# A change to a kernel

A Trainium2 kernel in raw Bass. Each change is traced through the code before it is run; then its result is given, and at the end why.

## The inputs

From the reference program:

~~~python
kernel_name = 'mk_adaln_d1_jaxref_r4_93bb07'
~~~

The reference program's inputs, by name, type and shape:

~~~text
L0_attn_x: float32 [4, 1024, 256]
L0_attn_Wq: float32 [256, 256]
L0_attn_Wk: float32 [256, 256]
L0_attn_Wv: float32 [256, 256]
L0_attn_Wo: float32 [256, 256]
L0_ffn_gate_w: float32 [16, 256]
L0_ffn_w_gate: float32 [16, 256, 128]
L0_ffn_w_up: float32 [16, 256, 128]
L0_ffn_w_down: float32 [16, 128, 256]
L0_ffn_ws_gate: float32 [256, 128]
L0_ffn_ws_up: float32 [256, 128]
L0_ffn_ws_down: float32 [128, 256]
L0_c: float32 [4, 256]
L0_wmod: float32 [256, 1536]
~~~

## The kernel

This version passes the check below. Parts that the changes do not touch are left out, as marked.

~~~python
from contextlib import ExitStack
import concourse.bass as bass
from concourse import mybir
ALU = mybir.AluOpType
ACT = mybir.ActivationFunctionType
AX = mybir.AxisListType
F32 = mybir.dt.float32
BF16 = mybir.dt.bfloat16
I32 = mybir.dt.int32
U32 = mybir.dt.uint32
ds = bass.ds
SP, PE = mybir.EngineType.SP, mybir.EngineType.PE
P = 128
MASKED = -1e30
EPS = 1e-5
SATURATED = 16.6355
UNROLL = 4
SPARE = 2 * UNROLL
def bass_adaln_attention_moe(nc, x, wq, wk, wv, wo, gate_w, w_gate, w_up, w_down, ws_gate, ws_up,
                             ws_down, cond, w_mod, out):
    B, T, D = x.shape
    NE, _, M = w_gate.shape
    H, SINKS, WINDOW = 16, 4, 128
    DH = D // H
    SCALE = DH ** -0.5
    TOPK, ROUTE_SCALE = 2, 2.5
    C = D // P
    CH = H // C
    HG = H // 4
    TPB = T // P
    TILES = B * TPB
    GROUP = 4
    GPB = TPB // GROUP
    CAP = B * T // P + 1
    MAX_TILES = (B * T * TOPK - NE) // P + NE
    MAX_TILES += -MAX_TILES % UNROLL
    MIN_TILES = B * T * TOPK // P
    TABLE = MAX_TILES + UNROLL
    ROWS = (NE * CAP + SPARE) * P
    NB = B * SINKS
    DA = DH + 1
    DX = D + 2
    PAD = 2.0 ** 20
    NR = NE + 2 * M
    assert WINDOW == P and D == 2 * P and M == P and H * SINKS == 64
    with ExitStack() as ctx:
        def sb(name, shape, dt=F32):
            return ctx.enter_context(nc.sbuf_tensor(name, shape, dt))
        def sem(name):
            return ctx.enter_context(nc.semaphore(name))
        slots = nc.dram_tensor("slots", (ROWS, DX), F32, kind="Internal").ap()
        ys = nc.dram_tensor("ys", (TOPK * B * T + TABLE * P, D), F32, kind="Internal").ap()
        mod_rows_out = nc.dram_tensor("mod_rows_out", (B, 4 * D), F32, kind="Internal").ap()
        bank = [ctx.enter_context(nc.psum_tensor(f"bank{i}", [P, 512], F32)) for i in range(8)]
        ident = sb("ident", [P, P])
        ident_b = sb("ident_b", [P, P], BF16)
        before_b = sb("before_b", [P, P], BF16)
        ones_b = sb("ones_b", [P, P], BF16)
        causal_b = sb("causal_b", [P, P], BF16)
        small_mask_b = sb("small_mask_b", [NB, B * H * SINKS], BF16)
# ... lines 61 to 94 left out
        GA, SB_, CB, GB = range(4)
        NORMED = slice(0, 2), slice(2, TPB - 1), slice(TPB - 1, TPB)
# ... lines 97 to 99 left out
        def norm_no(b, n):
            return norms.index(f"{n}{b}") + 1
        PT_BANK = 6, 6, 4, 6, 5
# ... lines 103 to 145 left out
        sg = sb("sg", [P, UNROLL, M])
        act_sb = sb("act_sb", [P, UNROLL, M])
        act_t = sb("act_t", [P, UNROLL, P])
        logit = sb("logit", [P, TPB, NE])
        top_v = sb("top_v", [P, TPB, 8])
        top_i = sb("top_i", [P, TPB, 8], U32)
        top_if = sb("top_if", [P, GROUP, TOPK])
        hot = sb("hot", [P, TOPK, GROUP, NE])
        mask_b = sb("mask_b", [P, GROUP, NE], BF16)
        mask_sum = sb("mask_sum", [P, NE])
        counted_b = sb("counted_b", [P, 2, NE], BF16)
        place = sb("place", [P, GROUP, NE])
        at_place = sb("at_place", [P, TOPK, GROUP, NE])
        slot_f = sb("slot_f", [P, TOPK, GROUP])
        slot_i = sb("slot_i", [P, TOPK, TPB], I32)
        val_all = sb("val_all", [P, TOPK, TILES])
        e_neg = sb("e_neg", [P, TOPK * TILES])
        score = sb("score", [P, TOPK, TILES])
        total = sb("total", [P, TILES])
        w_tok = sb("w_tok", [P, TOPK * TILES])
        steps_no = sb("steps_no", [P, TABLE])
        row_no = sb("row_no", [P, CAP - 1])
        n_e = sb("n_e", [P, NE])
        over = sb("over", [P, NE, CAP - 1])
        nt_e = sb("nt_e", [P, NE])
        ones_row = sb("ones_row", [P, NE])
        end_e = sb("end_e", [P, NE])
        tile_e = sb("tile_e", [P, TABLE])
        jump = sb("jump", [1, NE])
        past = wmod_flat[:, 0:TABLE * NE].rearrange("p (t e) -> p t e", e=NE)
        past_jump = wmod_flat[0:1, TABLE * NE:2 * TABLE * NE].rearrange("p (t e) -> p t e", e=NE)
        past_rows = sb("past_rows", [1, TABLE])
        n_over = sb("n_over", [1, MAX_TILES // UNROLL])
        n_fours = sb("n_fours", [1, 1])
        tab = sb("tab", [1, 2 * TABLE], I32)
        misc = sb("misc", [1, NE + 1], I32)
        xt = p_flat[:, 0:UNROLL * DX].rearrange("p (k d) -> p k d", d=DX)
        pt_flat = pt_win[:].rearrange("p h n -> p (h n)")
        y_sb = pt_flat[:, 0:UNROLL * D].rearrange("p (k d) -> p k d", d=D)
        row_f = sb("row_f", [P, UNROLL])
        row_all = sb("row_all", [P, TABLE], I32)
        row_i = sb("row_i", [P, UNROLL], I32)
        QUAD = 4
        RING = NE * C * 2 * M // (QUAD * TOPK * D)
        got = w_gu[:].rearrange("p (t n d) -> p t n d", n=TOPK, d=D)
        names = """
        ld_cond ld_wmod ld_small ld_wqk ld_wv ld_ws ld_exp x_small pad_dmas
        const setup_t cond_ready mod_ps mod_rows mod_ready col_ps
        col_ready mod_out mod_in sm_gate_ps sm_gate_sb
        sm_veps sm_rs sm_xnr sm_chain sm_hr sm_proj sm_vps sm_kqr sm_vr sm_log sm_sub sm_exp sm_ptp sm_ptr
        sm_ops sm_or sm_otp sm_otr sm_out sm_done
        at_ch at_xn at_xnt at_h at_q at_k at_v at_qs at_ks at_vs at_log at_sub
        at_exp at_pt at_pts at_o at_on at_ot at_ots at_out at_x
        ln_ch ln_veps ln_rstd h_cent h_ready wsd_ready
        tr_ps tr_sb gu_ps tanh_ready act_ch act_ready aps_ready act_t_sb y_ps y_added lg_ready top_ch rt_ch masks rank_ps
        rank_read slots_ready
        cnt_ps tb tables row_copied waited_apart e_ready part_ready both_ready gated_ready out_ready saved
        """.split()
        S = {n: sem(n) for n in names}
        ld_x = [sem(f"ld_x{b}") for b in range(B)]
        (xt_in, ex_tr_ps, ex_ht, ex_gu_ps, ex_silu, ex_act_sb, ex_at_ps, ex_at_sb, ex_y_ps, ex_y_sb, row_ready,
         y_out, got_in) = [
            [sem(f"{n}{k}") for k in range(UNROLL)] for n in """
            xt_in ex_tr_ps ex_ht ex_gu_ps ex_silu ex_act_sb ex_at_ps ex_at_sb ex_y_ps ex_y_sb row_ready
            y_out got_in""".split()]
        scattered = [sem(f"scattered{j}") for j in range(0, TPB, 2)]
        def xcols(t):
            return xs[:, ds(t * D, D)]
        def mbc(b, kind, n=1):
            return mod_bc[:, ds(b * (4 * D) + kind * D, n * D)]
        class Chain:
            def __init__(self, eng, s, i=0, per=0, at=0):
                self.eng, self.s, self.i, self.per, self.n = eng, s, i, per, at
            def done(self, ins, alone=False):
                ins.then_inc(self.s, 1)
                self.n += 1
                wait = wait_apart if alone else type(self.eng).wait_ge
                wait(self.eng, self.s, self.i * self.per + self.n)
        def wait_apart(eng, s, value):
            eng.wait_ge(s, value)
            if not isinstance(value, int):
                eng.sem_inc(S["waited_apart"], 1)
        def pad_experts(eng, engine, first):
            rows = nc.values_load_multi_w_load_instructions(
                misc[0:1, first:first + NE // 2], (engine,), min_val=0, max_val=ROWS - P,
                skip_runtime_bounds_check_because="a count of at most all tokens, on its expert's first row")[1]
            for row in rows:
                eng.dma_start(slots[ds(row, P), :], pads[:]).then_inc(S["pad_dmas"], 16)
        def tile_count(eng):
            last4 = eng.value_load(misc[0:1, NE:NE + 1], min_val=MIN_TILES // UNROLL - 1,
                                   max_val=MAX_TILES // UNROLL - 1)
            return last4, eng.snap(last4 + 1)
        def table(engine, first, n, top):
            return nc.values_load_multi_w_load_instructions(
                tab[0:1, ds(first, n)], (engine,), min_val=0, max_val=top,
                skip_runtime_bounds_check_because="the experts' numbers and tiles are clamped where the table is made")[1]
# ... lines 242 to 292 left out
            def load(row, k):
                sp.dma_start(xt[:, k, :], slots[ds(row, P), :]).then_inc(xt_in[k], 16)
# ... lines 295 to 306 left out
            def load_rows(q):
                at = q % RING * QUAD
                sp.dma_start(got[:, at:at + QUAD, :, :],
                             ys[q * QUAD * TOPK * P:(q + 1) * QUAD * TOPK * P, :]
                             .rearrange("(t p n) d -> p t n d", t=QUAD, n=TOPK)).then_inc(got_in[q % RING], 16)
# ... lines 312 to 323 left out
        def _(pool):
# ... lines 325 to 357 left out
            c.done(pool.affine_select(out=before_b[:], in_=before_b[:], pattern=[[-1, P]], compare_op=ALU.is_ge,
                                      fill=1.0, base=0, channel_multiplier=1))
            c.done(pool.memset(ones_b[:], 1.0))
            c.done(pool.memset(v_aug[:], 1.0))
            c.done(pool.memset(counted_b[:], 0.0))
            c.done(pool.memset(pads[:], 0.0))
            c.done(pool.memset(pads[:, D:D + 1], PAD))
            c.done(pool.iota(token2[:], pattern=[[2 * P, TILES]], base=0, channel_multiplier=2,
                             allow_small_or_imprecise_dtypes=True))
            c.done(pool.iota(pad_row[:], pattern=[[P, TABLE]], base=TOPK * B * T, channel_multiplier=1,
                             allow_small_or_imprecise_dtypes=True))
            c.done(pool.memset(ones_row[:], 1.0))
            c.done(pool.iota(expert_no[:], pattern=[[1, NE]], base=0, channel_multiplier=0,
                             allow_small_or_imprecise_dtypes=True))
            c.done(pool.iota(expert_row[:], pattern=[[CAP * P, NE]], base=0, channel_multiplier=0,
                             allow_small_or_imprecise_dtypes=True))
            c.done(pool.iota(steps_no[:], pattern=[[1, TABLE]], base=0, channel_multiplier=0,
                             allow_small_or_imprecise_dtypes=True))
            c.done(pool.iota(row_no[:], pattern=[[P, CAP - 1]], base=0, channel_multiplier=0,
                             allow_small_or_imprecise_dtypes=True))
            assert c.n == N_CONST
            def rsqrt(b, n, r):
                pool.wait_ge(S["ln_veps"], norm_no(b, n))
                pool.tensor_tensor(rstd[:, r], veps[:, r], minus_half[:, r], ALU.pow).then_inc(S["ln_rstd"], 1)
            def scatter(j):
                for k in range(TOPK):
                    pool.indirect_dma_start(
                        out=slots, out_offset=bass.IndirectOffsetOnAxis(ap=slot_i[:, k, j:j + 1], axis=0),
                        in_=h_sb[:, j, :], in_offset=None).then_inc(scattered[j // 2], 16)
            def norms_ahead(b):
                pool.wait_ge(S["ln_veps"], norm_no(b, "a"))
                pool.tensor_tensor(at_rs[:, 1:2], at_rs[:, 0:1], minus_half[:, 0:1], ALU.pow)\
                    .then_inc(S["ln_rstd"], 1)
                rsqrt(b, 0, NORMED[0])
# ... lines 392 to 394 left out
            for b in range(B):
                rsqrt(b, 1, NORMED[1])
                if b > 0:
                    pool.wait_ge(S["slots_ready"], b * GPB)
                    scatter(GROUP)
                    scatter(GROUP + 1)
                    pool.wait_ge(S["y_ps"], b * TPB)
                pool.tensor_tensor(wsd_gated[:], wsd_sb[:], mbc(b, GB), ALU.mult).then_inc(S["wsd_ready"], 1)
                if b > 0:
                    scatter(GROUP + 2)
                    scatter(GROUP + 3)
                pool.wait_ge(S["slots_ready"], b * GPB + 1)
                scatter(0)
                if b + 1 < B:
# ... lines 409 to 412 left out
                scatter(3)
            pool.wait_ge(S["slots_ready"], B * GPB)
            for j in range(GROUP, TPB):
                scatter(j)
            pool.wait_ge(S["tables"], 2)
            last4, fours = tile_count(pool)
            def put(t, k, u, n):
                wait_apart(pool, row_ready[k], n * 2)
                if u is not None:
                    wait_apart(pool, y_out[k], u * 16)
                pool.tensor_copy(row_i[:, k:k + 1], row_all[:, ds(t, 1)]).then_inc(S["row_copied"], 1)
                wait_apart(pool, ex_y_sb[k], n)
                wait_apart(pool, S["row_copied"], t + 1)
                pool.indirect_dma_start(out=ys, out_offset=bass.IndirectOffsetOnAxis(ap=row_i[:, k:k + 1], axis=0),
                                        in_=y_sb[:, k, :], in_offset=None).then_inc(y_out[k], 16)
# ... lines 428 to 438 left out
        def _(act):
# ... lines 440 to 444 left out
            act.wait_ge(S["ld_cond"], 16)
            act.activation(cond_act[:], cond_in[:], ACT.Silu).then_inc(S["cond_ready"], 1)
            act.wait_ge(S["setup_t"], 1)
            copy(cond_t[:].rearrange("p c b -> p (c b)"), bank[0][:, 0:C * B]).then_inc(S["cond_ready"], 1)
# ... lines 449 to 457 left out
            def tanh(b, j):
                act.wait_ge(S["gu_ps"], b * TPB + j)
                act.activation(sg[:, (j - 1) % UNROLL, :], bank[1][:, NE:NE + M], ACT.Tanh, scale=0.5)\
                    .then_inc(S["tanh_ready"], 1)
            def act_copy(b, j):
                act.wait_ge(S["aps_ready"], b * TPB + j - 1)
                copy(act_t[:, (j - 2) % UNROLL, :], bank[2][:, 0:P]).then_inc(S["act_t_sb"], 1)
            def h_copy(b, j):
                act.wait_ge(S["tr_ps"], b * TPB + j + 1)
                copy(ht[:, j % UNROLL, :, :].rearrange("p c n -> p (c n)"), bank[0][:, 0:D]).then_inc(S["tr_sb"], 1)
            def at_exp(b, g):
                act.wait_ge(S["at_sub"], b * (HG + 1) + g + 1)
                if g == HG:
                    act.activation(p_sink[:], p_sink[:], ACT.Exp, scale=SCALE).then_inc(S["at_exp"], 1)
                    return
                for i in range(4):
                    h = 4 * g + i
                    last = act.activation(p_win[:, h, :], bank[4 + g % 2][:, i * P:(i + 1) * P], ACT.Exp, scale=SCALE,
                                          bias=less_max[:, h:h + 1])
                last.then_inc(S["at_exp"], 1)
            def at_probs(b, g):
                act.wait_ge(S["at_pt"], b * (HG + 1) + g + 1)
                if g < HG:
                    copy(pt_win[:, 4 * g:4 * g + 4, :].rearrange("p h n -> p (h n)"), bank[PT_BANK[g]][:])\
                        .then_inc(S["at_pts"], 1)
                else:
                    copy(pt_sink[:], bank[PT_BANK[g]][0:H * SINKS, 0:P]).then_inc(S["at_pts"], 1)
            def second_keys(b, heads):
                for i in heads:
                    last = act.activation(kt_bd[:, 1, i, :], bank[4][:, 2 * P:3 * P], ACT.Copy,
                                          scale=own_rows[:, i:i + 1])
                if i == CH - 1:
                    last.then_inc(S["at_qs"], 1)
# ... lines 491 to 498 left out
                    elif j == 2:
                        at_probs(b, 0)
                    elif j == 3:
                        at_probs(b, 1)
                    elif j == 4:
                        at_probs(b, 3)
                        at_probs(b, 4)
                    elif j == 5:
                        act.wait_ge(S["at_ot"], b + 1)
                        copy(o_t[:].rearrange("p c n -> p (c n)"), bank[6][:, 0:D]).then_inc(S["at_ots"], 1)
                    if b or j >= 2:
                        act_copy(b, j)
                    h_copy(b, j)
                    if j == 0:
                        second_keys(b, range(3, CH))
                        act.wait_ge(S["at_v"], b + 1)
                        copy(v_aug[:, :, 0:DH], bank[6][:, 0:D].rearrange("p (h s) -> p h s", s=DH))\
                            .then_inc(S["at_vs"], 1)
                    elif j == 1:
                        at_exp(b, 0)
                    elif j == 2:
                        at_exp(b, 1)
                        at_exp(b, 2)
                    elif j == 3:
                        at_exp(b, 3)
                        at_exp(b, 4)
                        at_probs(b, 2)
            tanh(B, 0)
            act_copy(B, 0)
            act_copy(B, 1)
            act.wait_ge(S["tables"], 1)
            pad_experts(act, mybir.EngineType.Activation, NE // 2)
            act.activation(e_neg[:], val_all[:].rearrange("p k t -> p (k t)"), ACT.Exp, scale=-1.0)\
                .then_inc(S["e_ready"], 1)
            act.wait_ge(S["tables"], 2)
            last4, fours = tile_count(act)
            def ex_h(k, n):
                act.wait_ge(ex_tr_ps[k], n)
                copy(ht[:, k, :, :].rearrange("p c n -> p (c n)"), bank[k % 2][:, 0:D]).then_inc(ex_ht[k], 1)
            def ex_s(k, n):
                act.wait_ge(ex_gu_ps[k], n)
                act.activation(sg[:, k, :], bank[2 + k % 2][:, 0:M], ACT.Silu).then_inc(ex_silu[k], 1)
            ex_h(0, 1)
            for k in range(UNROLL):
                ex_h((k + 1) % UNROLL, 1 if k < UNROLL - 1 else 2)
                ex_s(k, 1)
            with act.Fori(1, fours) as u:
                n = act.snap(u + 1)
                for k in range(UNROLL - 1):
                    ex_h(k + 1, n)
                    ex_s(k, n)
                ex_h(0, n + 1)
                ex_s(UNROLL - 1, n)
            for t in range(TILES):
                q, k = t // QUAD, t % (RING * QUAD)
                act.wait_ge(got_in[q % RING], 16 * (q // RING + 1))
                act.activation(got[:, k, 0, :], got[:, k, 0, :], ACT.Copy, scale=w_tok[:, t:t + 1])\
                    .then_inc(S["part_ready"], 1)
        @block.tensor
        def _(pe):
            mm = nc.tensor.matmul
            def transpose(o, i):
                n = i.shape[0]
                return nc.tensor.transpose(o, i, ident[0:n, 0:n])
            def at_tr(b):
                pe.wait_ge(S["at_xn"], b + 1)
                for k in range(C):
                    last = transpose(bank[7][:, k * P:(k + 1) * P], at_xn_sb[:, k * P:(k + 1) * P])
                last.then_inc(S["at_xnt"], 1)
# ... lines 568 to 574 left out
            for s in range(2 * C):
                for k in range(C):
                    last = mm(bank[2][:, s * B:(s + 1) * B], wmod_sb[:, k, s * P:(s + 1) * P], cond_t[:, k, :],
                              start=(k == 0), stop=(k == C - 1))
            last.then_inc(S["col_ps"], 1)
# ... lines 580 to 583 left out
            for n in (1, 2):
                for k in range(C):
                    last = mm(bank[4 + n][0:B, :], cond_t[:, k, :], wmod_sb[:, k, n * 2 * D:(n + 1) * 2 * D],
                              start=(k == 0), stop=(k == C - 1))
            last.then_inc(S["mod_ps"], 1)
# ... lines 589 to 593 left out
            for n, w in enumerate((wk_sb, wq_sb)):
                for c in range(C):
                    o = (n * C + c) * NB
                    for k in range(C):
                        last = mm(bank[1][:, o:o + NB], w[:, k, c * P:(c + 1) * P],
                                  sm_h[:, k, n, :, :].rearrange("p b i -> p (b i)"), start=(k == 0),
                                  stop=(k == C - 1))
# ... lines 601 to 603 left out
            for b in range(B):
                for k in range(C):
                    last = mm(bank[2 + b // 2][0:H * SINKS, (b % 2) * D:(b % 2 + 1) * D],
                              sm_hrep[:, (k * B + b) * H * SINKS:(k * B + b + 1) * H * SINKS], wv_sb[:, k, :],
                              start=(k == 0), stop=(k == C - 1))
            last.then_inc(S["sm_vps"], 1)
            pe.wait_ge(S["mod_ready"], 1)
            pe.wait_ge(S["const"], N_CONST)
            mm(bank[6][0:NB, 0:D], pick_rows[:], mod[:, 2 * D:3 * D], start=True, stop=True)\
                .then_inc(S["sm_gate_ps"], 1)
            pe.wait_ge(S["sm_kqr"], 1 + C)
            logits = bank[4][0:NB, 0:B * H * SINKS].rearrange("q (b h k) -> q b h k", b=B, h=H)
            mm(bank[4][0:NB, 0:B * H * SINKS], ident_b[0:NB, 0:NB], small_mask_b[:], start=True, stop=False,
               skip_group_check=True)
            for c in range(C):
                last = mm(logits.rearrange("q b (c i) k -> q c i b k", c=C)[:, c], sm_q_t[:, c, :],
                          sink_kt[:, c, :, :].rearrange("p i (b k) -> p i b k", b=B), start=False,
                          stop=(c == C - 1), skip_group_check=True)
            last.then_inc(S["sm_log"], 1)
            pe.wait_ge(S["sm_exp"], 1)
# ... lines 624 to 630 left out
            for b in range(B):
                last = mm(bank[6][0:NB, 0:H * DA], sm_pt[:, b, :], sink_v[:, b * H * DA:(b + 1) * H * DA],
                          start=(b == 0), stop=(b == B - 1))
            last.then_inc(S["sm_ops"], 1)
# ... lines 635 to 641 left out
            for k in range(C):
                last = mm(bank[7][0:NB, 0:D], sm_ot[:, k, :], wo_sb[:, k, :], start=(k == 0), stop=(k == C - 1))
            last.then_inc(S["sm_out"], 1)
            pe.wait_ge(S["ld_ws"], 48)
            def at_qkv(b):
                pe.wait_ge(S["at_h"], b * C + C)
                for w, c, o, s in ((wk_sb, 0, bank[5][:, 0:P], "at_k"), (wq_sb, 0, bank[4][:, 0:P], None),
                                   (wq_sb, 1, bank[4][:, P:2 * P], None), (wk_sb, 1, bank[4][:, 2 * P:3 * P], "at_q")):
                    for k in range(C):
                        last = mm(o, w[:, k, c * P:(c + 1) * P], at_ht[:, k, :], start=(k == 0), stop=(k == C - 1))
                    if s:
                        last.then_inc(S[s], 1)
                for k in range(C):
                    last = mm(bank[6][:, 0:D], at_ht[:, k, :], wv_sb[:, k, :], start=(k == 0), stop=(k == C - 1))
                last.then_inc(S["at_v"], 1)
            def at_sinks(b):
                pe.wait_ge(S["at_qs"], b * 2 + 1)
                for c in range(C):
                    last = mm(bank[7][:, c * CH * SINKS:(c + 1) * CH * SINKS], qt[:, c, :],
                              sink_kt[:, c, :, ds(b * SINKS, SINKS)], start=True, stop=True)
                last.then_inc(S["at_log"], 1)
            def at_logits(b, g):
                o = bank[4 + g % 2][:]
                if g >= 2:
                    pe.wait_ge(S["at_exp"], b * (HG + 1) + g - 1)
                if g == 0:
                    pe.wait_ge(S["at_ks"], b + 1)
                    pe.wait_ge(S["at_qs"], b * 2 + 2)
                mm(o, ident_b[:], causal_b[:].unsqueeze(1).to_broadcast([P, 4, P]), start=True, stop=False,
                   skip_group_check=True)
                c, i = divmod(4 * g, CH)
                mm(o, qt[:, c, :], kt_bd[:, c, i:i + 4, :].rearrange("p i n -> p (i n)"), start=False, stop=True,
                   skip_group_check=True).then_inc(S["at_log"], 1)
            def at_probs_t(b, g):
                (wait_apart if g == HG else type(pe).wait_ge)(pe, S["at_exp"], b * (HG + 1) + g + 1)
                if g in (1, 3):
                    pe.wait_ge(S["at_pts"], b * (HG + 1) + (g + 1) // 2)
                if g == HG:
                    transpose(bank[PT_BANK[g]][0:H * SINKS, 0:P], p_sink[:].rearrange("q h k -> q (h k)"))\
                        .then_inc(S["at_pt"], 1)
                    return
                for i in range(4):
                    last = transpose(bank[PT_BANK[g]][:, i * P:(i + 1) * P], p_win[:, 4 * g + i, :])
                last.then_inc(S["at_pt"], 1)
            def at_values(b):
                wait_apart(pe, S["at_pts"], b * (HG + 1) + HG + 1)
                mm(bank[7][:, 0:H * DA], pt_sink[:], sink_v[:, ds(b * (H * DA), H * DA)], start=True, stop=False,
                   skip_group_check=True)
                for h in range(H):
                    last = mm(bank[7][:, h * DA:(h + 1) * DA], pt_win[:, h, :], v_aug[:, h, :], start=False,
                              stop=(h == H - 1), skip_group_check=True)
                last.then_inc(S["at_o"], 1)
            def at_out_t(b):
                pe.wait_ge(S["at_on"], b + 1)
                for k in range(C):
                    last = transpose(bank[6][:, k * P:(k + 1) * P],
                                     o_n[:].rearrange("q h s -> q (h s)")[:, k * P:(k + 1) * P])
                last.then_inc(S["at_ot"], 1)
            def at_project(b):
                pe.wait_ge(S["at_ots"], b + 1)
                for k in range(C):
                    last = mm(bank[5][:, 0:D], o_t[:, k, :], wo_sb[:, k, :], start=(k == 0), stop=(k == C - 1))
                last.then_inc(S["at_out"], 1)
            def tr(b, j):
                pe.wait_ge(S["h_ready"], b * TPB + j + 1)
                for k in range(C):
                    last = transpose(bank[0][:, k * P:(k + 1) * P], h_sb[:, j, k * P:(k + 1) * P])
                last.then_inc(S["tr_ps"], 1)
            def gate_up(b, j, first=False):
                pe.wait_ge(S["tr_sb"], b * TPB + j)
                if not first or j >= 2:
                    pe.wait_ge(S["act_ready"], b * TPB + j - 1)
                    pe.wait_ge(S["lg_ready"], b * TPB + j - 1)
                for k in range(C):
                    last = mm(bank[1][:, 0:NR], ht[:, (j - 1) % UNROLL, k, :], w_route[:, k, :],
                              start=(k == 0), stop=(k == C - 1))
                last.then_inc(S["gu_ps"], 1)
            def act_tr(b, j, first=False):
                pe.wait_ge(S["act_ready"], b * TPB + j - 1)
                if not first or j >= 3:
                    pe.wait_ge(S["act_t_sb"], b * TPB + j - 2)
                transpose(bank[2][:, 0:P], act_sb[:, (j - 2) % UNROLL, :]).then_inc(S["aps_ready"], 1)
            def down(b, j, first=False):
                pe.wait_ge(S["act_t_sb"], b * TPB + j - 2)
                if j == 3:
                    pe.wait_ge(S["wsd_ready"], b + 1)
                if not first or j >= 4:
                    pe.wait_ge(S["y_added"], b * TPB + j - 3)
                if j == 2 or j == GROUP + 2:
                    pe.wait_ge(S["rank_read"], b * GPB + j // GROUP)
                mm(bank[3][:, 0:D], act_t[:, (j - 3) % UNROLL, :], wsd_gated[:], start=True, stop=True)\
                    .then_inc(S["y_ps"], 1)
            def rank(b, j):
                g = 1 if j == 1 else 0
                pe.wait_ge(S["masks"], b * GPB + 1 - g)
                pe.wait_ge(S["y_added"], b * TPB + j - 3)
                o = bank[3][:, D:D + GROUP * NE]
                mm(o, ones_b[:], counted_b[:, g, :].unsqueeze(1).to_broadcast([P, GROUP, NE]), start=True,
                   stop=False, skip_group_check=True)
                last = mm(o, before_b[:], mask_b[:].rearrange("p t e -> p (t e)"), start=False, stop=False,
                          skip_group_check=True)
                for i in range(GROUP - 1):
                    last = mm(bank[3][:, D + (i + 1) * NE:D + GROUP * NE], ones_b[:],
                              mask_b[:, i:i + 1, :].to_broadcast([P, GROUP - 1 - i, NE]), start=False,
                              stop=(i == GROUP - 2), skip_group_check=True)
                last.then_inc(S["rank_ps"], 1)
            for b in range(B):
# ... lines 749 to 757 left out
                        at_logits(b, 1)
                    elif j == 2:
                        at_logits(b, 2)
                        pe.wait_ge(S["at_vs"], b + 1)
                        at_probs_t(b, 0)
                    elif j == 3:
                        at_logits(b, 3)
                        at_probs_t(b, 1)
                    elif j == 4:
                        at_probs_t(b, 3)
                        at_probs_t(b, 4)
                    elif j == 5:
                        at_out_t(b)
                    if before or j >= 2:
                        act_tr(b, j, b == 0)
                    if (before and j == 1) or j == GROUP + 1:
                        rank(b, j)
                    if j == 5:
                        at_project(b)
                    elif j == TPB - 1 and b + 1 < B:
                        at_tr(b + 1)
                    tr(b, j)
                    if before or j >= 3:
                        down(b, j, b == 0)
                    if j == 3:
                        at_probs_t(b, 2)
                    elif j == 4:
                        at_values(b)
            gate_up(B, 0)
            act_tr(B, 0)
            down(B, 0)
            act_tr(B, 1)
            rank(B, 1)
            down(B, 1)
            down(B, 2)
            pe.wait_ge(S["rank_read"], B * GPB)
            pe.wait_ge(S["rt_ch"], RT_CH * GPB * B)
            mm(bank[0][:, 0:NE], ones_b[:], counted_b[:, 0, :], start=True, stop=True).then_inc(S["cnt_ps"], 1)
            pe.wait_ge(S["tables"], 2)
            pe.wait_ge(S["ld_exp"], 16 * (2 * C + 1))
            last4, fours = tile_count(pe)
            def ex_tr(k, n):
                pe.wait_ge(xt_in[k], n * 16)
                for c in range(C):
                    last = transpose(bank[k % 2][:, c * P:(c + 1) * P], xt[:, k, c * P:(c + 1) * P])
                last.then_inc(ex_tr_ps[k], 1)
            def ex_gu(k, e, n):
                pe.wait_ge(ex_ht[k], n)
                for c in range(C):
                    last = mm(bank[2 + k % 2][:, 0:2 * M], ht[:, k, c, :], w_gu[:, ds(e + c * NE * 2 * M, 2 * M)],
                              start=(c == 0), stop=(c == C - 1))
                last.then_inc(ex_gu_ps[k], 1)
            def ex_at(k, n):
                pe.wait_ge(ex_act_sb[k], n)
                transpose(bank[4 + k % 2][:, 0:P], act_sb[:, k, :]).then_inc(ex_at_ps[k], 1)
            def ex_dn(k, e, n):
                pe.wait_ge(ex_at_sb[k], n)
                mm(bank[6 + k % 2][:, 0:D], act_t[:, k, :], w_dn[:, ds(e, D)], start=True, stop=True)\
                    .then_inc(ex_y_ps[k], 1)
            e = table(PE, 0, UNROLL, (NE - 1) * 2 * M)
            ex_tr(0, 1)
            for k in range(UNROLL):
                ex_tr((k + 1) % UNROLL, 1 if k < UNROLL - 1 else 2)
                ex_gu(k, e[k], 1)
                if k >= 1:
                    ex_at(k - 1, 1)
                if k >= 2:
                    ex_dn(k - 2, e[k - 2], 1)
            with pe.Fori(1, fours) as u:
                e = table(PE, u * UNROLL - 2, UNROLL + 2, (NE - 1) * 2 * M)
                n = pe.snap(u + 1)
                for k in range(UNROLL):
# ... lines 830 to 838 left out
        def _(dve):
# ... lines 840 to 842 left out
            def at_norm(b, at):
                at.done(v.bn_stats(at_stats[:], xcols(b * TPB + TPB - 1)), alone=True)
                at.done(v.bn_aggr(at_mv[:], at_stats[:]))
                v.tensor_scalar(at_rs[:, 0:1], at_mv[:, 1:2], EPS, None, ALU.add).then_inc(S["ln_veps"], 1)
            def at_xn(b):
                dve.wait_ge(S["ln_rstd"], norm_no(b, "a"))
                v.tensor_scalar(at_xn_sb[:], xcols(b * TPB + TPB - 1), at_mv[:, 0:1], at_rs[:, 1:2], ALU.subtract,
                                ALU.mult).then_inc(S["at_xn"], 1)
            def at_modulate(b):
                dve.wait_ge(S["at_xnt"], b + 1)
                for k in range(C):
                    v.tensor_scalar(at_ht[:, k, :], bank[7][:, k * P:(k + 1) * P],
                                    mod_col[:, ds(b + (C + k) * B, 1)], mod_col[:, ds(b + k * B, 1)],
                                    ALU.mult, ALU.add).then_inc(S["at_h"], 1)
            def at_keys(b):
                dve.wait_ge(S["at_k"], b + 1)
                v.tensor_tensor(kt_bd[:, 0, :, :], bank[5][:, 0:P].unsqueeze(1).to_broadcast([P, CH, P]),
                                own_rows[:].unsqueeze(2).to_broadcast([P, CH, P]), ALU.mult).then_inc(S["at_ks"], 1)
            def at_sink_max(b, at):
                dve.wait_ge(S["at_log"], b * (HG + 1) + 1)
                at.done(v.tensor_reduce(m_sink[:], ls, AX.X, ALU.max))
            def at_less_max(b, g, at):
                dve.wait_ge(S["at_log"], b * (HG + 1) + g + 2)
                hs = slice(4 * g, 4 * g + 4)
                at.done(v.tensor_reduce(m_win[:, hs], lws[g], AX.X, ALU.max))
                at.done(v.tensor_tensor(m_all[:, hs], m_win[:, hs], m_sink[:, hs], ALU.max))
                v.tensor_scalar(less_max[:, hs], m_all[:, hs], -SCALE, None, ALU.mult).then_inc(S["at_sub"], 1)
            def at_sinks_less_max(b):
                v.tensor_tensor(p_sink[:], ls, m_all[:].unsqueeze(2).to_broadcast([P, H, SINKS]), ALU.subtract)\
                    .then_inc(S["at_sub"], 1)
            def at_normalise(b, at):
                dve.wait_ge(S["at_o"], b + 1)
                ob = bank[7][:, 0:H * DA].rearrange("q (h s) -> q h s", h=H)
                at.done(v.reciprocal(rden[:], ob[:, :, DH]))
                v.tensor_tensor(o_n[:], ob[:, :, 0:DH], rden[:].unsqueeze(2).to_broadcast([P, H, DH]), ALU.mult)\
                    .then_inc(S["at_on"], 1)
            def at_add(b, at):
                dve.wait_ge(S["at_out"], b + 1)
                at.done(v.tensor_tensor(o_g[:], bank[5][:, 0:D], mbc(b, GA), ALU.mult))
                tail = xcols(b * TPB + TPB - 1)
                v.tensor_tensor(tail, tail, o_g[:], ALU.add).then_inc(S["at_x"], 1)
# ... lines 884 to 895 left out
            def h_tile(b, j, first):
                dve.wait_ge(S["ln_rstd"], norm_no(b, 0 if j < 2 else 1 if j < TPB - 1 else 2))
                v.scalar_tensor_tensor(centred[:, j % 2, :], xcols(b * TPB + j), mv[:, j, 0:1], mbc(b, CB),
                                       ALU.subtract, ALU.mult).then_inc(S["h_cent"], 1)
                if not first:
                    dve.wait_ge(scattered[j // 2], b * (2 * 16 * TOPK))
                wait_apart(dve, S["h_cent"], b * TPB + j + 1)
                v.scalar_tensor_tensor(h_sb[:, j, 0:D], centred[:, j % 2, :], rstd[:, j:j + 1], mbc(b, SB_),
                                       ALU.mult, ALU.add).then_inc(S["h_ready"], 1)
            def activation(b, j):
                k = (j - 1) % TPB
                dve.wait_ge(S["tanh_ready"], b * TPB + j)
                v.scalar_tensor_tensor(act_sb[:, k % UNROLL, :], sg[:, k % UNROLL, :], 1.0, bank[1][:, NE + M:NR],
                                       ALU.add, ALU.mult).then_inc(S["act_ch"], 1)
                v.tensor_scalar(logit[:, k, :], bank[1][:, 0:NE], SATURATED, None, ALU.min)\
                    .then_inc(S["lg_ready"], 1)
                wait_apart(dve, S["act_ch"], b * TPB + j)
                v.scalar_tensor_tensor(act_sb[:, k % UNROLL, :], bank[1][:, NE:NE + M], 0.5,
                                       act_sb[:, k % UNROLL, :], ALU.mult, ALU.mult).then_inc(S["act_ready"], 1)
                wait_apart(dve, S["lg_ready"], b * TPB + j)
                v.max(top_v[:, k, :], logit[:, k, :]).then_inc(S["top_ch"], 1)
                wait_apart(dve, S["top_ch"], b * (2 * TPB) + 2 * j - 1)
                v.max_index(top_i[:, k, :], top_v[:, k, :], logit[:, k, :]).then_inc(S["top_ch"], 1)
            def add_y(b, j):
                dve.wait_ge(S["y_ps"], b * TPB + j - 2)
                x = xcols(b * TPB + j - 3)
                v.tensor_tensor(x, x, bank[3][:, 0:D], ALU.add).then_inc(S["y_added"], 1)
            def chosen(b, j):
                first = b * TPB + j - GROUP
                g = 1 if j == 0 else 0
                r = slice(g * GROUP, (g + 1) * GROUP)
                rt = Chain(dve, S["rt_ch"], b, GPB * RT_CH, -g * RT_CH)
                dve.wait_ge(S["top_ch"], b * (2 * TPB) + 2 * j)
                v.tensor_copy(val_all[:, :, ds(first, GROUP)], top_v[:, r, 0:TOPK].rearrange("p t k -> p k t"))\
                    .then_inc(S["rt_ch"], 1)
                rt.n += 1
                rt.done(v.tensor_copy(top_if[:], top_i[:, r, 0:TOPK]))
                for n in range(TOPK):
                    rt.done(v.tensor_tensor(hot[:, n, :, :], expert_no[:].unsqueeze(1).to_broadcast([P, GROUP, NE]),
                                            top_if[:, :, n:n + 1].to_broadcast([P, GROUP, NE]), ALU.is_equal))
                for col, src in ((D, token2[:, ds(first, GROUP)]), (D + 1, top_if[:, :, 0])):
                    v.tensor_copy(h_sb[:, r, col], src).then_inc(S["rt_ch"], 1)
                    rt.n += 1
                v.tensor_tensor(mask_b[:], hot[:, 0, :, :], hot[:, 1, :, :], ALU.add).then_inc(S["masks"], 1)
                dve.wait_ge(S["masks"], b * GPB + 1 - g)
                rt.done(v.tensor_reduce(mask_sum[:], mask_b[:].rearrange("p t e -> p e t"), AX.X, ALU.add))
                return rt
            def placed(b, j, rt):
                g = 1 if j == 1 else 0
                dve.wait_ge(S["rank_ps"], b * GPB + 1 - g)
                wait_apart(dve, S["y_ps"], b * TPB + j - 2)
                v.tensor_tensor(place[:], bank[3][:, D:D + GROUP * NE].rearrange("p (t e) -> p t e", e=NE),
                                expert_row[:].unsqueeze(1).to_broadcast([P, GROUP, NE]), ALU.add)\
                    .then_inc(S["rank_read"], 1)
                rt.done(v.tensor_tensor(counted_b[:, 1 - g, :], counted_b[:, g, :], mask_sum[:], ALU.add))
                dve.wait_ge(S["rank_read"], b * GPB + 1 - g)
                for n in range(TOPK):
                    rt.done(v.tensor_tensor(at_place[:, n, :, :], place[:], hot[:, n, :, :], ALU.mult))
                rt.done(v.tensor_reduce(slot_f[:], at_place[:], AX.X, ALU.add))
                r = slice(g * GROUP, (g + 1) * GROUP)
                v.tensor_copy(slot_i[:, :, r], slot_f[:]).then_inc(S["slots_ready"], 1)
            dve.wait_ge(S["ld_small"], 48 * B)
            ch = Chain(dve, S["sm_chain"])
            ch.done(v.bn_stats(sm_stats[:], sm_in))
            ch.done(v.bn_aggr(sm_mv[:], sm_stats[:]))
            v.tensor_scalar(sm_rstd[:, 0:1], sm_mv[:, 1:2], EPS, None, ALU.add).then_inc(S["sm_veps"], 1)
            dve.wait_ge(S["sm_rs"], 1)
            v.tensor_scalar(sm_xn, sm_in, sm_mv[:, 0:1], sm_rstd[:, 1:2], ALU.subtract, ALU.mult)\
                .then_inc(S["sm_xnr"], 1)
            dve.wait_ge(S["col_ps"], 1)
            v.tensor_copy(mod_col[:, 0:C * B], bank[2][:, 0:C * B]).then_inc(S["col_ready"], 1)
            v.tensor_scalar(mod_col[:, C * B:2 * C * B], bank[2][:, C * B:2 * C * B], 1.0, None, ALU.add)\
                .then_inc(S["col_ready"], 1)
            dve.wait_ge(S["col_ready"], 2)
            dve.wait_ge(S["setup_t"], 2)
            for k in range(C):
                view = bank[0][:, k * 2 * NB:(k + 1) * 2 * NB].rearrange("p (n b i) -> p n b i", n=2, b=B)
                for b in range(B):
                    v.tensor_scalar(sm_h[:, k, :, b, :], view[:, :, b, :],
                                    mod_col[:, (C + k) * B + b:(C + k) * B + b + 1],
                                    mod_col[:, k * B + b:k * B + b + 1], ALU.mult, ALU.add).then_inc(S["sm_hr"], 1)
            dve.wait_ge(S["sm_hr"], C * B)
            for k in range(C):
                rep = sm_hrep[:, k * B * H * SINKS:(k + 1) * B * H * SINKS]
                v.tensor_copy(rep.rearrange("p (b h i) -> p b h i", b=B, h=H),
                              sm_h[:, k, 0, :, :].unsqueeze(2).to_broadcast([P, B, H, SINKS]))\
                    .then_inc(S["sm_hr"], 1)
            dve.wait_ge(S["mod_ps"], 1)
            for n in (1, 2):
# ... lines 985 to 1042 left out
            for b in range(B):
                first = b == 0
                h_tile(b, 0, first)
                if not first:
                    add_y(b - 1, 7)
                    activation(b, 0)
                at_keys(b)
                if not first:
                    rt = chosen(b, 0)
                h_tile(b, 1, first)
                if not first:
                    add_y(b, 0)
                else:
                    dve.wait_ge(S["x_small"], 16 * B)
# ... lines 1057 to 1061 left out
                if not first:
                    placed(b, 1, rt)
                    add_y(b, 1)
                at_less_max(b, 1, at)
                activation(b, 2)
                at_less_max(b, 2, at)
                h_tile(b, 3, first)
                if not first:
                    add_y(b, 2)
                activation(b, 3)
                at_less_max(b, 3, at)
                at_sinks_less_max(b)
                h_tile(b, 4, first)
                add_y(b, 3)
                activation(b, 4)
                rt = chosen(b, 4)
                h_tile(b, 5, first)
                add_y(b, 4)
                at_normalise(b, at)
                activation(b, 5)
                h_tile(b, 6, first)
                at_add(b, at)
                placed(b, 5, rt)
                add_y(b, 5)
                activation(b, 6)
                if b + 1 < B:
                    dve.wait_ge(ld_x[b + 1], 16)
                    at_norm(b + 1, at)
                    norm_stats(b + 1, 0, ln)
                dve.wait_ge(S["at_x"], b + 1)
                norm_stats(b, 2, ln)
                if b + 1 < B:
                    at_xn(b + 1)
                h_tile(b, 7, first)
                add_y(b, 6)
                if b + 1 < B:
                    at_modulate(b + 1)
                activation(b, 7)
                if b + 1 < B:
                    norm_stats(b + 1, 1, ln)
            add_y(B - 1, 7)
            activation(B, 0)
            add_y(B, 0)
            rt = chosen(B, 0)
            placed(B, 1, rt)
            add_y(B, 1)
            add_y(B, 2)
            dve.wait_ge(S["cnt_ps"], 1)
            dve.wait_ge(S["slots_ready"], B * GPB)
            tb = Chain(dve, S["tb"])
            tb.done(v.tensor_copy(n_e[:], bank[0][:, 0:NE]))
            v.tensor_tensor(misc[:, 0:NE], n_e[0:1, :], expert_row[0:1, :], ALU.add).then_inc(S["tables"], 1)
            tb.done(v.tensor_tensor(over[:], n_e[:].unsqueeze(2).to_broadcast([P, NE, CAP - 1]),
                                    row_no[:].unsqueeze(1).to_broadcast([P, NE, CAP - 1]), ALU.is_gt))
            tb.done(v.tensor_reduce(nt_e[:], over[:], AX.X, ALU.add))
            tb.done(v.tensor_tensor_scan(end_e[:], ones_row[:], nt_e[:], 0.0, ALU.mult, ALU.add))
            tb.done(v.tensor_scalar(jump[:], nt_e[0:1, :], -float(P), float(CAP * P), ALU.mult, ALU.add))
            tb.done(v.tensor_tensor(past, steps_no[:].unsqueeze(2).to_broadcast([P, TABLE, NE]),
                                    end_e[:].unsqueeze(1).to_broadcast([P, TABLE, NE]), ALU.is_ge))
            tb.done(v.tensor_tensor(past_jump, past[0:1, :, :], jump[:].unsqueeze(1).to_broadcast([1, TABLE, NE]),
                                    ALU.mult))
            tb.done(v.tensor_reduce(past_rows[:], past_jump, AX.X, ALU.add))
            tb.done(v.tensor_reduce(tile_e[:], past, AX.X, ALU.add))
            tb.done(v.tensor_tensor(n_over[:], end_e[0:1, NE - 1:NE].to_broadcast([1, MAX_TILES // UNROLL]),
                                    steps_no[0:1, 0:MAX_TILES:UNROLL], ALU.is_gt))
            tb.done(v.tensor_scalar(tile_e[:], tile_e[:], float(NE - 1), None, ALU.min))
            tb.done(v.tensor_reduce(n_fours[:], n_over[:], AX.X, ALU.add))
            tb.done(v.tensor_scalar(tab[:, 0:TABLE], tile_e[0:1, :], float(2 * M), None, ALU.mult))
            tb.done(v.scalar_tensor_tensor(tab[:, TABLE:2 * TABLE], steps_no[0:1, :], float(P), past_rows[:], ALU.mult,
                                           ALU.add))
            v.tensor_scalar(misc[:, NE:NE + 1], n_fours[:], -1.0, None, ALU.add).then_inc(S["tables"], 1)
            dve.wait_ge(S["e_ready"], 1)
            sc = score[:].rearrange("p k t -> p (k t)")
            tb.done(v.tensor_scalar(e_neg[:], e_neg[:], 1.0, None, ALU.add))
            tb.done(v.reciprocal(sc, e_neg[:]))
            tb.done(v.tensor_tensor(total[:], score[:, 0, :], score[:, 1, :], ALU.add))
            tb.done(v.tensor_scalar(total[:], total[:], 1e-20, None, ALU.add))
            tb.done(v.reciprocal(total[:], total[:]))
            for n in range(TOPK):
                tb.done(v.scalar_tensor_tensor(w_tok[:, n * TILES:(n + 1) * TILES], score[:, n, :], ROUTE_SCALE,
                                              total[:], ALU.mult, ALU.mult))
            dve.wait_ge(S["tables"], 2)
            last4, fours = tile_count(dve)
            def ex_act(k, n):
                dve.wait_ge(ex_silu[k], n)
                v.tensor_tensor(act_sb[:, k, :], bank[2 + k % 2][:, M:2 * M], sg[:, k, :], ALU.mult)\
                    .then_inc(ex_act_sb[k], 1)
            def ex_at(k, n):
                dve.wait_ge(ex_at_ps[k], n)
                v.tensor_copy(act_t[:, k, :], bank[4 + k % 2][:, 0:P]).then_inc(ex_at_sb[k], 1)
            def ex_y(k, n, stored):
                dve.wait_ge(ex_y_ps[k], n)
                if stored is not None:
                    dve.wait_ge(y_out[k], stored * 16)
                v.tensor_copy(y_sb[:, k, :], bank[6 + k % 2][:, 0:D]).then_inc(ex_y_sb[k], 1)
            def rows(t, k, n):
                dve.wait_ge(xt_in[k], n * 16)
                v.scalar_tensor_tensor(row_f[:, k:k + 1], xt[:, k, D + 1:DX], tile_e[:, ds(t, 1)],
                                       xt[:, k, D:D + 1], ALU.not_equal, ALU.add).then_inc(row_ready[k], 1)
                wait_apart(dve, row_ready[k], n * 2 - 1)
                v.tensor_tensor(row_all[:, ds(t, 1)], row_f[:, k:k + 1], pad_row[:, ds(t, 1)], ALU.min)\
                    .then_inc(row_ready[k], 1)
            for t in range(2 * UNROLL):
                k, n = t % UNROLL, t // UNROLL + 1
                rows(t, k, n)
                ex_act(k, n)
                if t >= 1:
                    ex_at((t - 1) % UNROLL, (t - 1) // UNROLL + 1)
                if t >= 2:
                    ex_y((t - 2) % UNROLL, (t - 2) // UNROLL + 1, 1 if t - 2 >= UNROLL else None)
            with dve.Fori(2, fours) as u:
                n = dve.snap(u + 1)
                for k in range(UNROLL):
                    rows(u * UNROLL + k, k, n)
                    ex_act(k, n)
                    ex_at((k - 1) % UNROLL, n if k >= 1 else u)
                    ex_y((k - 2) % UNROLL, n if k >= 2 else u, u if k >= 2 else u - 1)
            ex_at(UNROLL - 1, fours)
            ex_y(UNROLL - 2, fours, last4)
            ex_y(UNROLL - 1, fours, last4)
            for t in range(TILES):
                k = t % (RING * QUAD)
                dve.wait_ge(S["part_ready"], t + 1)
                v.scalar_tensor_tensor(got[:, k, 1, :], got[:, k, 1, :], w_tok[:, t + TILES:t + TILES + 1],
                                       got[:, k, 0, :], ALU.mult, ALU.add).then_inc(S["both_ready"], 1)
                dve.wait_ge(S["both_ready"], t + 1)
                v.tensor_tensor(got[:, k, 0, :], got[:, k, 1, :], mbc(t // TPB, GB), ALU.mult)\
                    .then_inc(S["gated_ready"], 1)
N_CONST = 31
RT_CH = 11
_INS = ["L0_attn_x", "L0_attn_Wq", "L0_attn_Wk", "L0_attn_Wv", "L0_attn_Wo", "L0_ffn_gate_w", "L0_ffn_w_gate",
        "L0_ffn_w_up", "L0_ffn_w_down", "L0_ffn_ws_gate", "L0_ffn_ws_up", "L0_ffn_ws_down", "L0_c", "L0_wmod"]
_OUTS = [((4, 1024, 256), "float32")]
def kernel(**inputs):
    import numpy as _np
    import concourse.bacc as _bacc
    from concourse import mybir as _mybir
    from concourse.bass_utils import run_bass_kernel_spmd as _run
    nc = _bacc.Bacc("TRN2", target_bir_lowering=False, num_devices=1)
    arrays, args = {}, []
    for name in _INS:
        a = _np.ascontiguousarray(inputs[name])
        arrays[f"in_{name}_dram"] = a
        args.append(nc.dram_tensor(f"in_{name}_dram", a.shape, _mybir.dt.from_np(a.dtype), kind="ExternalInput").ap())
    for i, (shape, dtype) in enumerate(_OUTS):
        dt = _mybir.dt.from_np(_np.dtype(dtype))
        args.append(nc.dram_tensor(f"out_{i}_dram", shape, dt, kind="ExternalOutput").ap())
    bass_adaln_attention_moe(nc, *args)
    r = _run(nc, [arrays], core_ids=[0])
    got = tuple(r.results[0][f"out_{i}_dram"] for i in range(len(_OUTS)))
    return got[0]
~~~

## The check

Each version is built for the chip and then run in the instruction-level simulator with its race detector on. The run must end, and the outputs must be finite and agree with the reference within bounds. A version can fail by a data race, a semaphore race, a deadlock, NaN or inf, wrong values, a read of memory that it has not written, or a refusal by the build. The simulator fills memory that was never written with NaN and refuses most reads of bytes that still belong to an earlier tile.

## Change 1, to the kernel above

~~~diff
--- before.py
+++ after.py
@@ -177,6 +177,7 @@
         past_rows = sb("past_rows", [1, TABLE])
         n_over = sb("n_over", [1, MAX_TILES // UNROLL])
         n_fours = sb("n_fours", [1, 1])
+        silu_first = sb("silu_first", [1, 1])
         tab = sb("tab", [1, 2 * TABLE], I32)
         misc = sb("misc", [1, NE + 1], I32)
         xt = p_flat[:, 0:UNROLL * DX].rearrange("p (k d) -> p k d", d=DX)
@@ -530,6 +531,7 @@
             pad_experts(act, mybir.EngineType.Activation, NE // 2)
             act.activation(e_neg[:], val_all[:].rearrange("p k t -> p (k t)"), ACT.Exp, scale=-1.0)\
                 .then_inc(S["e_ready"], 1)
+            act.activation(silu_first[:], ones_row[0:1, 0:1], ACT.Silu)
             act.wait_ge(S["tables"], 2)
             last4, fours = tile_count(act)
             def ex_h(k, n):
@@ -789,10 +791,9 @@
             act_tr(B, 1)
             rank(B, 1)
             down(B, 1)
+            pe.wait_ge(S["rt_ch"], RT_CH * GPB * B - AFTER_COUNTED)
+            mm(bank[0][:, 0:NE], ones_b[:], counted_b[:, 0, :], start=True, stop=True).then_inc(S["cnt_ps"], 1)
             down(B, 2)
-            pe.wait_ge(S["rank_read"], B * GPB)
-            pe.wait_ge(S["rt_ch"], RT_CH * GPB * B)
-            mm(bank[0][:, 0:NE], ones_b[:], counted_b[:, 0, :], start=True, stop=True).then_inc(S["cnt_ps"], 1)
             pe.wait_ge(S["tables"], 2)
             pe.wait_ge(S["ld_exp"], 16 * (2 * C + 1))
             last4, fours = tile_count(pe)
@@ -942,12 +943,12 @@
                 return rt
             def placed(b, j, rt):
                 g = 1 if j == 1 else 0
+                rt.done(v.tensor_tensor(counted_b[:, 1 - g, :], counted_b[:, g, :], mask_sum[:], ALU.add))
                 dve.wait_ge(S["rank_ps"], b * GPB + 1 - g)
                 wait_apart(dve, S["y_ps"], b * TPB + j - 2)
                 v.tensor_tensor(place[:], bank[3][:, D:D + GROUP * NE].rearrange("p (t e) -> p t e", e=NE),
                                 expert_row[:].unsqueeze(1).to_broadcast([P, GROUP, NE]), ALU.add)\
                     .then_inc(S["rank_read"], 1)
-                rt.done(v.tensor_tensor(counted_b[:, 1 - g, :], counted_b[:, g, :], mask_sum[:], ALU.add))
                 dve.wait_ge(S["rank_read"], b * GPB + 1 - g)
                 for n in range(TOPK):
                     rt.done(v.tensor_tensor(at_place[:, n, :, :], place[:], hot[:, n, :, :], ALU.mult))
@@ -1104,13 +1105,12 @@
             add_y(B, 0)
             rt = chosen(B, 0)
             placed(B, 1, rt)
-            add_y(B, 1)
-            add_y(B, 2)
             dve.wait_ge(S["cnt_ps"], 1)
             dve.wait_ge(S["slots_ready"], B * GPB)
             tb = Chain(dve, S["tb"])
             tb.done(v.tensor_copy(n_e[:], bank[0][:, 0:NE]))
             v.tensor_tensor(misc[:, 0:NE], n_e[0:1, :], expert_row[0:1, :], ALU.add).then_inc(S["tables"], 1)
+            add_y(B, 1)
             tb.done(v.tensor_tensor(over[:], n_e[:].unsqueeze(2).to_broadcast([P, NE, CAP - 1]),
                                     row_no[:].unsqueeze(1).to_broadcast([P, NE, CAP - 1]), ALU.is_gt))
             tb.done(v.tensor_reduce(nt_e[:], over[:], AX.X, ALU.add))
@@ -1130,6 +1130,7 @@
             tb.done(v.scalar_tensor_tensor(tab[:, TABLE:2 * TABLE], steps_no[0:1, :], float(P), past_rows[:], ALU.mult,
                                            ALU.add))
             v.tensor_scalar(misc[:, NE:NE + 1], n_fours[:], -1.0, None, ALU.add).then_inc(S["tables"], 1)
+            add_y(B, 2)
             dve.wait_ge(S["e_ready"], 1)
             sc = score[:].rearrange("p k t -> p (k t)")
             tb.done(v.tensor_scalar(e_neg[:], e_neg[:], 1.0, None, ALU.add))
@@ -1189,6 +1190,7 @@
                     .then_inc(S["gated_ready"], 1)
 N_CONST = 31
 RT_CH = 11
+AFTER_COUNTED = 3
 _INS = ["L0_attn_x", "L0_attn_Wq", "L0_attn_Wk", "L0_attn_Wv", "L0_attn_Wo", "L0_ffn_gate_w", "L0_ffn_w_gate",
         "L0_ffn_w_up", "L0_ffn_w_down", "L0_ffn_ws_gate", "L0_ffn_ws_up", "L0_ffn_ws_down", "L0_c", "L0_wmod"]
 _OUTS = [((4, 1024, 256), "float32")]
~~~

### Trace

1. Hunks in order.
 - New SBUF tile `silu_first`, [1, 1] F32.
 - ACT gains a Silu of `ones_row[0:1, 0:1]` into it, after the `e_neg` Exp.
 - PE moves the count matmul (bank 0) ahead of `down(B, 2)`. Its wait becomes `rt_ch` at RT_CH·GPB·B − AFTER_COUNTED, and the `rank_read` wait before it goes.
 - `placed` adds into `counted_b` before the `rank_ps` wait.
 - DVE moves `add_y(B, 1)` behind the first `tables` increment and `add_y(B, 2)` behind the second.
 - `AFTER_COUNTED = 3`.

2. Silu. Is `ones_row` written? Pool's `memset(ones_row[:], 1.0)` sits inside the waited const chain. DVE later uses `expert_row`, made after it in that chain, to produce `tables` 1, which ACT waits for. DVE's own const wait is not printed. No instruction reads `silu_first`, and an fp32 SBUF activation is legal. The growth is 4 bytes before padding. Closed.

3. The `rt_ch` count. B=4, TPB=8, GPB=2, so the total is 88.
 - In each group `chosen` gives val 1, top_if 2, hot 3–4, two copies 5–6, mask_sum 7.
 - `placed` gives counted 8, at_place 9–10, slot_f 11.
 - The last group starts at 77, so the new wait is 85 = 77 + 8, exactly the `counted_b` add. The mask_sum `done` already waited for 84, and at_place is issued only after DVE's wait for 85, so no other increment can meet it.

4. The early `counted_b` write. Can PE still be reading the target slice?
 - With g=0 slice 1 is written, whose last reader was the preceding g=1 `rank`. DVE waited for that `rank_ps` in the preceding `placed`.
 - With g=1 slice 0 is written, last read by the g=0 `rank`, waited for likewise.
 - The current `rank` reads slice g, which this add only reads. `mask_sum` was waited for in `chosen`. Closed.

5. Count matmul in bank 0. The last `tr(3, 7)` result is copied by ACT, which raises `tr_sb` to 32, and `gate_up(B, 0)` waits for 32. The matmul reads slice 0, written with g=1. DVE reads bank 0 after `cnt_ps`. `down(B, 2)` has its own wait: j=2 gives `rank_read` 8+0, so the removed wait is still met there.

6. Is there a cycle? `down(B, 2)` needs `y_added` 31, from `add_y(B, 1)`, which follows `cnt_ps` on DVE. The count matmul precedes `down(B, 2)` on PE and needs only 85. `placed(B, 1)` needs `y_ps` 31, from `down(B, 1)`, also earlier. `add_y(B, 2)` needs `y_ps` 32, and PE issues `down(B, 2)` before its `tables` 2 wait. No cycle.

7. Bank 3 between the two moved adds. `add_y(B, 1)` reads after `y_ps` 31; the next PE write is `down(B, 2)`, held by `y_added` 31. That pair is ordered.

8. What follows `down(B, 2)` in bank 3? `ex_gu(1, ...)` writes `bank[2 + k % 2][:, 0:2 * M]`, bank 3, columns 0–255, exactly the columns that `add_y(B, 2)` reads as `bank[3][:, 0:D]`. Formerly `tables` 2 was raised after that read in DVE order. Now the read follows `tables` 2, so PE's wait for 2 no longer covers it.

9. Does another wait cover it? PE issues ex_tr(0), ex_tr(1), ex_gu(0), ex_tr(2), ex_gu(1), ex_at(0).
 - `ex_gu(1)` needs `ex_ht[1]`, from ACT's `ex_h(1, 1)`, which needs `ex_tr_ps[1]`, which needs `xt_in[1]`, from SP's load.
 - ACT itself only waited for `tables` 2.
 - The first DVE signal behind `add_y(B, 2)` that PE waits for is `ex_act_sb[0]`, in `ex_at(0)`, after `ex_gu(1)`.
 - `y_added` is waited for at most at 31 in the printed PE code. SP's waits before its loads are left out.

10. The Trainium skill's PSUM page says engines sharing a bank and quadrant need a semaphore between them, since the hardware does not arbitrate. Load latency may keep the two apart in time, but that is no ordering. The remaining adds touch `xs` tiles 30 and 31; their final reader is not printed.

11. Weighing: counts, waits and the count matmul hold. The expected fault is DVE's `add_y(B, 2)` read of bank 3 unordered against PE's first `ex_gu(1)` write there; only an unseen SP wait could order it. The forecast is a data race.

Verdict before the run: it fails with a data race (chance of passing: 14 in 100).

### Result

The version failed with a data race.

~~~text
PsumBankConflict: PSUM bank conflict (core 0): PE WRITE(bank3) and the earlier DVE READ(bank3) both use PSUM bank 3, partitions 0-31, and nothing orders them: the earlier instruction is DVE instruction #601 and engine PE is only synchronized with DVE instructions through #600.
Prior Instruction I-3689 : DVE TensorTensor wait:S[y_ps]>=32 out=[dt.float32@xs_set+7936:[[8192, 128], [1, 256]]] in=[dt.float32@xs_set+7936:[[8192, 128], [1, 256]], dt.float32@bank3_set:[[512, 128], [1, 256]]] op=AluOpType.add  update:S[y_added]++1
Current Instruction I-2350 :  PE Matmult out=[dt.float32@bank3_set:[[512, 128], [1, 256]]] in=[dt.float32@w_gu_set:R[PE_tmp_2348][[8192, 128], [1, 256]], dt.float32@ht_set+256:[[1024, 128], [1, 128]]] start_tensor_calc=True stop_tensor_calc=False tile_size=(128, 128) tile_position=(0, 0) 
~~~

## Trying a fix

Steps 8 and 9 found this fault. I-3689, DVE #601 with `y_ps` >= 32, is `add_y(B, 2)`; I-2350 is a PE `ex_gu` write to bank 3. PE is synchronized only through #600, the `tables` 2 write. PE must wait for `y_added` at `B * TPB`, that is 32.

~~~diff
--- before.py
+++ after.py
@@ -797,4 +797,5 @@
             pe.wait_ge(S["tables"], 2)
             pe.wait_ge(S["ld_exp"], 16 * (2 * C + 1))
+            pe.wait_ge(S["y_added"], B * TPB)
             last4, fours = tile_count(pe)
             def ex_tr(k, n):
~~~

`add_y(B, 2)` raises `y_added` to 32, its last value, so the wait counts every increment and none can race with it. PE then orders every expert matmul after the bank 3 read. No cycle arises: that add needs `y_ps` 32 from `down(B, 2)`, issued before the wait. What remains is a second fault hidden behind the first, most likely in left-out lines that read the last `xs` tiles; `gated_ready` follows both adds on DVE, so that is unlikely. Chance of passing: 91 in 100.

The patched version passed the check.

The run confirms that a PE wait for `y_added` at 32 orders the bank 3 pair and ends the run without deadlock; the patched version was not run on a chip. The patch cures the fault and keeps every move of change 1. It also holds `ex_tr(0, 1)`, `ex_tr(1, 1)`, `ex_tr(2, 1)` and the first `ex_gu`, which do not touch bank 3, so their overlap with `add_y(B, 2)` is given up.

## Why change 1 failed

The deciding rule, from the Trainium skill's PSUM page, is that two engines on one bank and quadrant must be ordered by a semaphore. Before change 1, both closing `add_y` calls preceded the `tables` increments on DVE, so PE's wait for `tables` 2 covered the read. The page says the chip does not arbitrate: an overlap raises `PSUM_COLLISION` and spoils data. Whether load latency would keep the two apart on a chip was not tried.

The trace in hindsight. The forecast was right, and steps 8 and 9 decided it. The recount holds: `rt_ch` 88 − 3 = 85 = 77 + 8; `y_added` 4·8 + 2 − 3 = 31; `y_ps` 32 for the last add; 2·M = D = 256 columns.

Step 9 left SP's unprinted waits open; the message settles that none orders this pair. Step 2's DVE const wait and step 10's final reader of `xs` tiles 30 and 31 also rest on left-out lines; the failing run does not settle the final reader. The patched version keeps all the moves of change 1, and the check accepts them there.

To carry over. When a PSUM read moves past a semaphore increment, look for the next writer of that bank on another engine, including code that reuses the bank under another index, and check that a wait before the write still covers the read.
